# A change to a kernel

A Trainium2 kernel in raw Bass. Each change is traced through the code before it is run; then its result is given, and at the end why.

## The inputs

From the reference program:

~~~python
kernel_name = 'mk_decoder_preln_d1_seqx_r4_77c778'
~~~

The reference program's inputs, by name, type and shape:

~~~text
x: float32 [2, 1024, 256]
ctx_1024: float32 [2, 154, 256]
L0_attn_Wq: float32 [256, 256]
L0_attn_bq: float32 [256]
L0_attn_Wk: float32 [256, 256]
L0_attn_bk: float32 [256]
L0_attn_Wv: float32 [256, 256]
L0_attn_bv: float32 [256]
L0_xattn_g1: float32 [256]
L0_xattn_b1: float32 [256]
L0_xattn_g2: float32 [256]
L0_xattn_b2: float32 [256]
L0_xattn_Wq: float32 [256, 512]
L0_xattn_Wkv: float32 [256, 1024]
L0_xattn_Wout: float32 [512, 256]
L0_xattn_bout: float32 [256]
L0_ffn_Wr: float32 [256, 8]
L0_ffn_br: float32 [8]
L0_ffn_W1: float32 [8, 256, 256]
L0_ffn_b1: float32 [8, 256]
L0_ffn_W2: float32 [8, 256, 256]
L0_ffn_b2: float32 [8, 256]
~~~

## The kernel

This version passes the check below. Parts that the changes do not touch are left out, as marked.

~~~python
from contextlib import ExitStack
import concourse.bass as bass
from concourse import mybir
ALU = mybir.AluOpType
ACT = mybir.ActivationFunctionType
AX = mybir.AxisListType.X
F32 = mybir.dt.float32
F32R = mybir.dt.float32r
BF16 = mybir.dt.bfloat16
I32 = mybir.dt.int32
P = 128
B, S, D = 2, 1024, 256
M = 154
CT = 77
H, DH = 8, 64
E = 8
KB = D // P
TB = S // P
T = B * TB
N = B * S
CAP = N // E
REM = M - P
HG = 4
RK = HG * REM
NBLK = H + H // HG
HM = H * M
REC = D + 4
EPS = 1e-5
FAR = 4096.0
SIMG = [(0, 3), (3, 6), (6, 8)]
SLAB = 212800
OUT_SPLIT = 6
def at(off, n):
    return slice(off, off + n) if isinstance(off, int) else bass.ds(off, n)
def batch_of(t):
    return t // TB if isinstance(t, int) else (t >> 3).with_bounds(min_val=0, max_val=B - 1)
def known_zero(t):
    return isinstance(t, int) and t == 0
def build(nc, x, ctx_in, Wq, bq, Wk, bk, Wv, bv, g1, b1, g2, b2, WqX, Wkv, Wout, bout, Wr, br, W1, fb1, W2, fb2, out):
    X = x.rearrange("b (t p) d -> p (b t) d", p=P)
    OUT = out.rearrange("b s d -> (b s) d")
    slots = nc.dram_tensor("slots", [N, REC], F32)
    def row(v):
        return v.rearrange("(a n) -> a n", a=1)
    sizes = {F32: 4, F32R: 4, I32: 4, BF16: 2}
    with ExitStack() as whole:
        def sem(ctx, name):
            return ctx.enter_context(nc.semaphore(name))
        slab = whole.enter_context(nc.sbuf_tensor("slab", [P, SLAB], mybir.dt.uint8))
        origin = nc.sbuf_base - SLAB
        def lay(start, things):
            made = []
            for name, shape, dt in things:
                n = sizes[dt]
                for k in shape[1:]:
                    n *= k
                start = (start + 31) // 32 * 32
                made.append(nc.alloc_sbuf_tensor_at(name, shape, dt, offset=origin + start))
                start += n
            assert start <= SLAB, (start, SLAB)
            return made, start
        ps = whole.enter_context(nc.psum_tensor("ps", [P, 8, 512], F32))
# ... lines 63 to 68 left out
        KW_AT = end = (end + 31) // 32 * 32
        (KWh, KWl), end = lay(end, [(f"KW{s}", [P, B * KB * HM], F32R) for s in "hl"])
        VW_AT = end
        (VWh, VWl), end = lay(end, [(f"VW{s}", [P, B * NBLK * D], F32R) for s in "hl"])
        XR_AT = end
        (xr,), end = lay(end, [("xr", [P, T * D], F32)])
        XT_AT = end
        (xhTh, xhTl), end = lay(end, [(f"xhT{s}", [P, B * KB * S], F32R) for s in "hl"])
        V_AT = end
        (Vh, Vl), TEMP = lay(end, [(f"V{s}", [P, T * D], F32R) for s in "hl"])
        xr3 = xr[:].rearrange("p (t c) -> p t c", c=D)
        ROW = 4 * D
# ... lines 81 to 105 left out
        with ExitStack() as ph:
# ... lines 107 to 110 left out
            Q = {n: sem(ph, "a_" + n) for n in names}
# ... lines 112 to 127 left out
            VWG = [(0, 2), (1, 3), (4, 6), (5, 7)]
# ... lines 129 to 195 left out
                def rstd(c):
                    pool.wait_ge(Q["xvar"], 2 * c + 2)
                    g.tensor_tensor(xrs[:, 4 * c:4 * c + 4], xmv[:, 4 * c:4 * c + 4, 1], mhalf[:], ALU.pow).then_inc(Q["xrstd"], 1)
                    pool.wait_ge(Q["xrstd"], c + 1)
                def split_lo(n):
                    hi, raw, lo = splits[n][1:]
                    pool.wait_ge(Q["split_hi"], n + 1)
                    g.tensor_tensor(lo, raw, hi.bitcast(F32), ALU.subtract).then_inc(Q["split_done"], 1)
                def values_of_rest():
                    pool.wait_ge(Q["rem_zero"], 2)
                    pool.wait_ge(Q["unit_lo"], number[("kv", 7)] + 1)
                    made = 0
                    for src, dst in ((vTh, vremh), (vTl, vreml)):
                        for h in range(HG):
                            r, c = slice(64 * (h % 2), 64 * (h % 2) + 64), REM * h
                            g.tensor_copy(dst[r, :, h // 2:4:2, c:c + REM],
                                          src[r, h // 2:4:2, :].rearrange("p j (b m) -> p b j m", b=B)[:, :, :, P:M].bitcast(F32)).then_inc(Q["rem_done"], 1)
                            made += 1
                            pool.wait_ge(Q["rem_done"], made)
                def add_bv(c):
                    if c == 0:
                        pool.wait_ge(Q["bv_ld"], 16)
                    pool.wait_ge(Q["xh_done"], 4 * c + 4)
                    xc = xr3[:, 4 * c:4 * c + 4, :]
                    g.tensor_tensor(xc, xc, bvb[:].rearrange("p (a d) -> p a d", a=1).broadcast_to([P, 4, D]), ALU.add).then_inc(Q["bv_done"], 1)
# ... lines 221 to 248 left out
                def split_high(n):
                    ld, hi, raw = splits[n][:3]
                    act.wait_ge(Q[ld], 16)
                    a(hi, raw, ACT.Copy).then_inc(Q["split_hi"], 1)
# ... lines 253 to 283 left out
            def _(dve):
                v = nc.vector
                def x_stats(tiles):
                    for t in tiles:
# ... lines 288 to 291 left out
                        if t % 4 == 3:
# ... lines 293 to 295 left out
                            dve.wait_ge(Q["xstat"], 8 * c + 8)
                            v.tensor_scalar(xmv[:, 4 * c:t + 1, 1], xmv[:, 4 * c:t + 1, 1], EPS, None, ALU.add).then_inc(Q["xvar"], 1)
                            v.tensor_scalar(xnm[:, 4 * c:t + 1], xmv[:, 4 * c:t + 1, 0], -1.0, None, ALU.mult).then_inc(Q["xvar"], 1)
                def unit_low(q):
                    dve.wait_ge(Q["unit_hi"], number[q] + 1)
                    src, hi, lo = pieces(q)
                    v.tensor_tensor(lo, src, hi.bitcast(F32), ALU.subtract).then_inc(Q["unit_lo"], 1)
# ... lines 303 to 308 left out
                dve.wait_ge(Q["cstat"], 8)
                v.tensor_scalar(cmv[:, :, 1], cmv[:, :, 1], EPS, None, ALU.add).then_inc(Q["cvar"], 1)
                x_stats(range(4))
                unit_low(("at", 0))
                unit_low(("at", 1))
                dve.wait_ge(Q["crstd"], 1)
                for a in range(4):
                    v.tensor_scalar(ctx_n[:, a, :], ctx_n[:, a, :], cmv[:, a, 0:1], crs[:, a:a + 1],
                                    ALU.subtract, ALU.mult).then_inc(Q["cz"], 1)
                dve.wait_ge(Q["bias_ld"], 32)
                for n, (w, bias, to) in enumerate(((wqr[:, 0, :], bkb, wqbk[:, 0:1]), (wqr[:, 1, :], bkb, wqbk[:, 1:2]),
                                                   (wkr[:, 0, :], bqb, cb[:, 0:1]), (wkr[:, 1, :], bqb, cb[:, 1:2]),
                                                   (bqb[:], bkb, qk[:]))):
                    v.tensor_tensor_reduce(prod[:, n, :], w, bias[:], 1.0, 0.0, ALU.mult, ALU.add, to).then_inc(Q["dots_done"], 1)
                dve.wait_ge(Q["dots_done"], 5)
                for q in items:
# ... lines 325 to 343 left out
                    elif kind == "V":
                        dve.wait_ge(Q["v_hi"], t + 1)
                        c = slice(t * D, (t + 1) * D)
                        v.tensor_tensor(Vl[:, c], ps[:, 2 + t % 2, 0:D], Vh[:, c].bitcast(F32), ALU.subtract)
                        v.tensor_tensor(u[:, t:t + 1], ps[:, 2 + t % 2, D:D + 1], qk[:], ALU.add).then_inc(Q["v_lo"], 1)
                    else:
                        unit_low(q)
            @block.tensor
            def _(pe):
                def product(o, a, b, first=True, last=True):
                    nc.tensor.matmul(o, a[0], b[0], start=first, stop=False)
                    nc.tensor.matmul(o, a[0], b[1], start=False, stop=False)
                    return nc.tensor.matmul(o, a[1], b[0], start=False, stop=last)
# ... lines 357 to 416 left out
                for q in items:
                    t = q[1]
                    if q[0] == "T":
# ... lines 420 to 422 left out
                        for k in range(KB):
                            last = nc.tensor.transpose(ps[:, t % 2, k * P:(k + 1) * P], xh[:, t % 2, k * P:(k + 1) * P], ident[:])
                        last.then_inc(Q["xt_mm"], 1)
                    elif q[0] == "V":
                        pe.wait_ge(Q["xt_lo"], t + 1)
# ... lines 428 to 436 left out
                    else:
                        unit(q)
        def keep_warm(n):
            for _ in range(n):
                nc.tensor.matmul(ps[:, 0, 0:P], ones[:], ones[:], start=True, stop=True)
        PSC = D ** -0.5
        P2SC = DH ** -0.5
        with ExitStack() as ph:
# ... lines 445 to 486 left out
            Q = {n: sem(ph, n) for n in names}
            holes = [KW_AT, KW_AT + 4 * B * KB * HM, VW_AT, VW_AT + 4 * B * NBLK * D,
                     XT_AT, XT_AT + 4 * B * KB * S, V_AT, V_AT + 4 * T * D]
            W = {}
# ... lines 491 to 499 left out
            SPLIT = {T - 1: (4, 0), T: (3, 0), T + 1: (3, 2), T + 2: (2, 2)}
# ... lines 501 to 512 left out
            def rec_of(t):
                return rec_last if isinstance(t, int) and t == T - 1 else rec
            def idx_of(t):
                return idx_last if isinstance(t, int) and t == T - 1 else idx
            def p2_of(t):
                return (P2z, P2rz) if isinstance(t, int) and t == T - 1 else (P2, P2r)
            def p2t_of(t):
                return (P2Thz, P2Tlz) if isinstance(t, int) and t == T - 1 else (P2Th, P2Tl)
            def piece(i, part):
                e, n = order[i]
                return W[n, part, e // (E // 2)][:, e % (E // 2), :]
            block = ph.enter_context(nc.Block())
            BIG = ps[:].rearrange("p b n -> p (b n)")
            def bank(i):
                return ps[:, i, :]
            def out_bank(t):
                return bank(6 if isinstance(t, int) and t == T - 1 else 3)
            def z3_bank(t):
                return bank(5 if isinstance(t, int) and t == T - 1 else 4)
            def score_bank(t):
                return 6 if isinstance(t, int) and t == 1 else 1
            def r3_of(t):
                return r3s[t - (T - 4) if isinstance(t, int) and t > T - 4 else 0]
            LOOP = (5, T - 1)
            def slots_of(eng, slot, first):
                for s in range(first, LOOP[0]):
                    slot(s, s % 2)
                with eng.Fori(*LOOP, 2) as s:
                    slot(s, 1)
                    slot(s + 1, 0)
                slot(LOOP[1], 1)
            def pairs(t):
                return t // 2 + 1 if isinstance(t, int) else (t >> 1) + 1
            def live(t):
                return not isinstance(t, int) or 0 <= t < T
# ... lines 548 to 554 left out
                def rows_out(t):
                    sp.wait_ge(Q["rec_x"], t + 1)
                    sp.dma_start(OUT[at(t * P, P), :], rec_of(t)[:, 0:D]).then_inc(Q["x2_out"], 16)
# ... lines 558 to 570 left out
            def _(pe):
                def mm(o, a, b, first=False, last=False):
                    return nc.tensor.matmul(o, a, b, start=first, stop=last)
                def product(o, a, b, first=True, last=True):
                    mm(o, a[0], b[0], first)
                    mm(o, a[0], b[1])
                    return mm(o, a[1], b[0], False, last)
                def project(t):
                    if not isinstance(t, int) or t >= 2:
                        pe.wait_ge(Q["tp_lo"], 2 * (t - 1))
                    t_even = t if isinstance(t, int) else t.with_bounds(min_val=LOOP[0] + 1, max_val=T - 2)
                    for k in range(KB):
                        for d in range(KB):
                            o = at(batch_of(t) * ((KB - 1) * S) + d * S + t_even * P, 2 * P)
                            last = product(bank(4)[:, k * 2 * P:(k + 1) * 2 * P], (Ah[:, d, k * P:(k + 1) * P], Al[:, d, k * P:(k + 1) * P]),
                                           (xhTh[:, o], xhTl[:, o]), d == 0, d == KB - 1)
                    last.then_inc(Q["g_mm"], 1)
                def p_turn(t):
                    pe.wait_ge(Q["p_done"], t + 1)
                    if isinstance(t, int) and t + 1 >= T:
                        pe.wait_ge(Q["g_lo"], T // 2)
                    else:
                        pe.wait_ge(Q["g_lo"], pairs(t + 1))
                    if not isinstance(t, int) or t >= 3:
                        pe.wait_ge(Q["x2_done"], t - 2)
                    for n in range(TB):
                        last = nc.tensor.transpose(BIG[:, (3 * 4 + n) * P:(3 * 4 + n + 1) * P], Pr[:, n * P:(n + 1) * P], ident[:])
                        if n % 4 == 3:
                            last.then_inc(Q["tp_mm"], 1)
                def p2_turn(t):
                    pe.wait_ge(Q["x1_done"], T if isinstance(t, int) and t + 2 > T else t + 2)
                    pe.wait_ge(Q["p_done"], T if isinstance(t, int) and t + 3 > T else t + 3)
                    for n in range(NBLK):
                        if n % 4 == 0:
                            pe.wait_ge(Q["p2_done"], 3 * t + n // 4 + 1)
                        if n < H:
                            src, rows = p2_of(t)[0][:, n * M:n * M + P], P
                        else:
                            h = (n - H) * HG
                            src = p2_of(t)[1][:, h:h + HG, :].rearrange("p h m -> p (h m)")
                            rows = RK
                        last = nc.tensor.transpose(BIG[0:rows, n * P:(n + 1) * P], src, ident[:])
                        if n % 4 == 3 or n == NBLK - 1:
                            last.then_inc(Q["t2_mm"], 1)
                def sim(t):
                    pe.wait_ge(Q["xn_lo"], t + 1)
                    b = batch_of(t)
                    for g in range(3):
                        if g == 2 and (not isinstance(t, int) or t >= 3):
# ... lines 620 to 628 left out
                def z3_turn(t):
                    pe.wait_ge(Q["z3_done"], t + 1)
                    pe.wait_ge(Q["tp_lo"], 2 * T if isinstance(t, int) and t + 4 > T else 2 * (t + 4))
                    for k in range(KB):
                        d = slice(k * P, (k + 1) * P)
                        last = nc.tensor.transpose(z3_bank(t)[:, d], z3[:, d], ident[:])
                    last.then_inc(Q["zt3_mm"], 1)
                def pv(t):
                    b = batch_of(t)
                    for n in range(TB):
                        if n % 4 == 0:
                            pe.wait_ge(Q["tp_lo"], 2 * t + n // 4 + 1)
                        if n == 0 and (not isinstance(t, int) or t >= 2):
                            pe.wait_ge(Q["t2_lo"], 3 * (t - 1) - 2)
                        c = slice(n * P, (n + 1) * P)
                        o = at((b * TB + n) * D, D)
                        last = product(bank(0)[:, 0:D], (PTh[:, c], PTl[:, c]), (Vh[:, o], Vl[:, o]), n == 0, n == TB - 1)
                    last.then_inc(Q["pv_mm"], 1)
                def logits(t):
                    if known_zero(t):
                        pe.wait_ge(Q["par_ld"], 80)
                    pe.wait_ge(Q["zt3_sb"], t + 1)
                    for k in range(KB):
                        last = mm(z3_bank(t)[:, 0:E], z3T[:, k * P:(k + 1) * P], wr[:, k, :], k == 0, k == KB - 1)
                    last.then_inc(Q["lg_mm"], 1)
                def scores(t, odd):
                    pe.wait_ge(Q["g_lo"], pairs(t))
                    if not isinstance(t, int) or t >= 3:
                        pe.wait_ge(Q["t2_lo"], 3 * (t - 2) if not isinstance(t, int) or t - 2 <= T else 3 * T)
                    b = batch_of(t)
                    c = slice(odd * P, (odd + 1) * P)
                    for h in range(2):
                        for k in range(KB):
                            o = at((b * KB + k) * S + h * 512, 512)
                            last = product(bank(score_bank(t) + h), (GTh[:, k, c], GTl[:, k, c]), (xhTh[:, o], xhTl[:, o]), k == 0, k == KB - 1)
                    last.then_inc(Q["s_mm"], 1)
                def count(t, sim_tile):
                    pe.wait_ge(Q["oh_done"], t + 1)
                    pe.wait_ge(Q["exp2"], 3 * T if isinstance(sim_tile, int) and sim_tile >= T else 3 * sim_tile + 3)
                    mm(bank(7)[:, 0:E], tri[:], oh[:], True, False)
                    mm(bank(7)[:, 0:E], ones[:], racc[:], False, True).then_inc(Q["cnt_mm"], 1)
                def outp(t, blocks):
                    b = batch_of(t)
                    o_bank = out_bank(t)
                    p2h, p2l = p2t_of(t)
                    for n in blocks:
                        if n == 0:
                            pe.wait_ge(Q["tp_lo"], 2 * T if isinstance(t, int) and t + 3 > T else 2 * (t + 3))
                        if n % 4 == 0:
                            pe.wait_ge(Q["t2_lo"], 3 * t + n // 4 + 1)
                        rows = P if n < H else RK
                        c = slice(n * P, (n + 1) * P)
                        o = at((b * NBLK + n) * D, D)
                        last = product(o_bank[:, 0:D], (p2h[0:rows, c], p2l[0:rows, c]), (VWh[0:rows, o], VWl[0:rows, o]),
                                       n == 0, n == NBLK - 1)
                    if NBLK - 1 in blocks:
                        last.then_inc(Q["out_mm"], 1)
                def z_turn(t):
                    pe.wait_ge(Q["zn_done"], t + 1)
                    if not known_zero(t):
                        pe.wait_ge(Q["exp2"], 3 * (t - 1) + 1)
                    for k in range(KB):
                        d = slice(k * P, (k + 1) * P)
                        last = nc.tensor.transpose(bank(5)[:, d], zn[:, d], ident[:])
                    last.then_inc(Q["zt_mm"], 1)
# ... lines 694 to 728 left out
                pv(1)
                sim(0)
                scores(2, 0)
                z_turn(1)
                slots_of(pe, slot, 3)
                p2_turn(T - 3)
                p_turn(T - 1)
                sim(T - 2)
                z3_turn(T - 4)
                pv(T - 1)
                logits(T - 4)
                outp(T - 3, range(NBLK))
                z_turn(T - 1)
                count(T - 4, T - 2)
                sim(T - 1)
                p2_turn(T - 2)
                z3_turn(T - 3)
                logits(T - 3)
                count(T - 3, T - 1)
                outp(T - 2, range(4))
                p2_turn(T - 1)
                outp(T - 2, range(4, NBLK))
                outp(T - 1, range(NBLK))
                z3_turn(T - 2)
                logits(T - 2)
                z3_turn(T - 1)
                logits(T - 1)
                count(T - 2, T)
                count(T - 1, T)
                keep_warm(40)
            @block.scalar
            def _(act):
                a = nc.scalar.activation
                def p_hi(t):
                    for h in range(2):
                        act.wait_ge(Q["tp_mm"], 2 * t + h + 1)
                        a(PTh[:, h * 512:(h + 1) * 512], bank(3 + h), ACT.Copy).then_inc(Q["tp_hi"], 1)
                def p2_hi(t):
                    for g in range(3):
                        act.wait_ge(Q["t2_mm"], 3 * t + g + 1)
                        rows, n = (P, 512) if g < 2 else (RK, 256)
                        a(p2t_of(t)[0][0:rows, g * 512:g * 512 + n], bank(g)[0:rows, 0:n], ACT.Copy).then_inc(Q["t2_hi"], 1)
                def exp2(t):
                    for g in range(3):
                        act.wait_ge(Q["nb2_done"], 3 * t + g + 1)
                        for n in range(*SIMG[g]):
                            o = (n - SIMG[g][0]) * M
                            last = a(p2_of(t)[0][:, n * M:(n + 1) * M], bank(5 + g)[:, o:o + M], ACT.Exp, bias=nb2[:, n:n + 1], scale=P2SC,
                                     accum_out=ss2[:, n:n + 1])
                        last.then_inc(Q["exp2"], 1)
                def record(t):
                    if not known_zero(t) and rec_of(t) is rec:
                        act.wait_ge(Q["scattered"], 16 * t)
                        act.wait_ge(Q["x2_out"], 16 * t)
                    act.wait_ge(Q["mv3_done"], t + 1)
                    a(rec_of(t)[:, 0:D + 1], x2s[:, 0:D + 1], ACT.Copy).then_inc(Q["rec_x"], 1)
                def gate(t):
                    act.wait_ge(Q["nmx3_done"], t + 1)
                    if not known_zero(t):
                        act.wait_ge(Q["gate_done"], t)
                    a(e8, lg, ACT.Exp, bias=nmx3, scale=1.0, accum_out=se).then_inc(Q["e8_done"], 1)
                def exps(t):
                    act.wait_ge(Q["s_nb"], t + 1)
                    if not known_zero(t):
                        act.wait_ge(Q["tp_mm"], 2 * t)
                        act.wait_ge(Q["rs_done"], t)
                    o = score_bank(t) * 512
                    a(Pr[:], BIG[:, o:o + S], ACT.Exp, bias=nb, scale=PSC, accum_out=ssum).then_inc(Q["p_done"], 1)
                def xn_hi(t):
                    act.wait_ge(Q["zt_mm"], t + 1)
                    a(xnTh[:], bank(5)[:, 0:D], ACT.Copy).then_inc(Q["xn_hi"], 1)
                def g_hi(t):
                    act.wait_ge(Q["g_mm"], pairs(t))
                    for k in range(KB):
                        last = a(GTh[:, k, :], bank(4)[:, k * 2 * P:(k + 1) * 2 * P], ACT.Identity, bias=cb[:, k:k + 1], scale=1.0)
                    last.then_inc(Q["g_hi"], 1)
                def weights_hi(s):
                    for share in shares[s]:
                        for i in share:
                            e, n = order[i]
                            act.wait_ge(w_ld[n, e // (E // 2)], 16)
                            a(piece(i, 0), piece(i, 2), ACT.Copy).then_inc(w_hi, 1)
# ... lines 811 to 856 left out
            def _(pool):
# ... lines 858 to 860 left out
                pool.wait_ge(Q["const_c"], 2)
                g.tensor_scalar(desc[:], q8, -1.0, float(E), ALU.mult, ALU.add).then_inc(Q["const_c"], 1)
                g.tensor_scalar(base[:], q8, float(CAP), 0.0, ALU.mult, ALU.add).then_inc(Q["const_c"], 1)
                last_row = pool.to_reg(N - 1)
                pool.wait_ge(Q["par_ld"], 80)
                def affine(t):
                    pool.wait_ge(Q["v1_done"], t + 1)
                    g.tensor_tensor(r1, v1, mhalf[:, 0:1], ALU.pow).then_inc(Q["r1_done"], 1)
                    pool.wait_ge(Q["z_done"], t + 1)
                    g.tensor_tensor(zn[:], zn[:], g1b[:], ALU.mult).then_inc(Q["zg_done"], 1)
                    pool.wait_ge(Q["zg_done"], t + 1)
                    g.tensor_tensor(zn[:], zn[:], b1b[:], ALU.add).then_inc(Q["zn_done"], 1)
                def residual(t):
                    g.tensor_tensor(xr[:, at(t * D, D)], x1s[:], boutb[:], ALU.add).then_inc(Q["xb_done"], 1)
                def norm(t):
                    pool.wait_ge(Q["rs2_done"], t + 1)
                    p2, p2r = p2_of(t)
                    p3 = p2[:].rearrange("p (h m) -> p h m", h=H)
                    r3d = rs2.rearrange("p (h a) -> p h a", a=1)
                    for h in (slice(0, H // 2), slice(H // 2, H)):
                        g.tensor_tensor(p3[:, h, 0:P], p3[:, h, 0:P], r3d[:, h, :].broadcast_to([P, H // 2, P]), ALU.mult).then_inc(Q["p2_done"], 1)
                    g.tensor_tensor(p2r[:], p3[:, :, P:M], r3d.broadcast_to([P, H, REM]), ALU.mult).then_inc(Q["p2_done"], 1)
                def scatter(t):
                    pool.wait_ge(Q["idx_done"], t + 1)
                    pool.wait_ge(Q["token_set"], t + 1)
                    pool.nop(nofuse=True)
                    g.indirect_dma_start(out=slots[:, :], out_offset=bass.IndirectOffsetOnAxis(ap=idx_of(t)[:], axis=0),
                                         in_=rec_of(t)[:], in_offset=None, bounds_check=last_row,
                                         oob_is_err=False, engine_sem=Q["idx_read"]).then_inc(Q["scattered"], 16)
                def rstd3(t):
                    pool.wait_ge(Q["v3_done"], t + 1)
                    g.tensor_tensor(r3_of(t), v3, mhalf[:, 0:1], ALU.pow).then_inc(Q["r3_done"], 1)
                def weights_lo(s):
                    for i in shares[s][0]:
                        pool.wait_ge(w_hi, i + 1)
                        g.tensor_tensor(piece(i, 1), piece(i, 2), piece(i, 0).bitcast(F32), ALU.subtract).then_inc(w_pool, 1)
                def slot(s, odd):
                    if live(s - 1):
                        affine(s - 1)
                    if live(s - 2):
                        norm(s - 2)
                    if live(s - 1):
                        residual(s - 1)
                    if live(s - 4):
                        scatter(s - 4)
                    if live(s - 3):
                        rstd3(s - 3)
# ... lines 908 to 925 left out
            def _(dve):
                v = nc.vector
                def p_lo(t):
                    for h in range(2):
                        dve.wait_ge(Q["tp_hi"], 2 * t + h + 1)
                        c = slice(h * 512, (h + 1) * 512)
                        v.tensor_tensor(PTl[:, c], bank(3 + h), PTh[:, c].bitcast(F32), ALU.subtract).then_inc(Q["tp_lo"], 1)
                    v.reciprocal(rs, ssum).then_inc(Q["rs_done"], 1)
                def x2_p2lo(t, p):
                    def p2_lo(g):
                        if live(p):
                            dve.wait_ge(Q["t2_hi"], 3 * p + g + 1)
                            rows, n = (P, 512) if g < 2 else (RK, 256)
                            c = slice(g * 512, g * 512 + n)
                            p2h, p2l = p2t_of(p)
                            v.tensor_tensor(p2l[0:rows, c], bank(g)[0:rows, 0:n], p2h[0:rows, c].bitcast(F32), ALU.subtract).then_inc(Q["t2_lo"], 1)
                    if live(t):
                        dve.wait_ge(Q["out_mm"], t + 1)
                        dve.wait_ge(Q["xb_done"], t + 1)
                        if not known_zero(t):
                            dve.wait_ge(Q["rec_x"], t)
                            dve.wait_ge(Q["z3_done"], t)
                        v.tensor_tensor(x2s[:, 0:D], out_bank(t)[:, 0:D], xr[:, at(t * D, D)], ALU.add).then_inc(Q["x2_done"], 1)
                        dve.wait_ge(Q["x2_done"], t + 1)
                        dve.nop(nofuse=True)
                        v.bn_stats(st3, x2s[:, 0:D]).then_inc(Q["st3_done"], 1)
                    p2_lo(0)
                    if live(t):
                        dve.wait_ge(Q["st3_done"], t + 1)
                        dve.nop(nofuse=True)
                        v.bn_aggr(x2s[:, D:D + 2], st3).then_inc(Q["mv3_done"], 1)
                    p2_lo(1)
                    if live(t):
                        dve.wait_ge(Q["mv3_done"], t + 1)
                        v.tensor_scalar(v3, x2s[:, D + 1:D + 2], EPS, None, ALU.add).then_inc(Q["v3_done"], 1)
                    p2_lo(2)
                def max2(t):
                    for g in range(3):
                        dve.wait_ge(Q["sim_mm"], 3 * t + g + 1)
                        h0, h1 = SIMG[g]
                        v.tensor_reduce(mx2[:, h0:h1], bank(5 + g)[:, 0:(h1 - h0) * M].rearrange("p (h m) -> p h m", m=M), AX,
                                        ALU.max).then_inc(Q["max2"], 1)
                        dve.wait_ge(Q["max2"], 3 * t + g + 1)
                        v.tensor_scalar(nb2[:, h0:h1], mx2[:, h0:h1], -P2SC, None, ALU.mult).then_inc(Q["nb2_done"], 1)
                def z3t_copy(t):
                    dve.wait_ge(Q["zt3_mm"], t + 1)
                    v.tensor_copy(z3T[:], z3_bank(t)[:, 0:D]).then_inc(Q["zt3_sb"], 1)
                def x1_route1(t, r):
                    if live(t):
                        dve.wait_ge(Q["pv_mm"], t + 1)
                        dve.wait_ge(Q["rs_done"], t + 1)
                        if not known_zero(t):
                            dve.wait_ge(Q["xb_done"], t)
                        v.scalar_tensor_tensor(out=x1s[:], in0=bank(0)[:, 0:D], scalar=rs, in1=xr[:, at(t * D, D)], op0=ALU.mult,
                                               op1=ALU.add).then_inc(Q["x1_done"], 1)
                    if live(r):
                        if known_zero(r):
                            dve.wait_ge(Q["par_ld"], 80)
                        dve.wait_ge(Q["lg_mm"], r + 1)
                        v.tensor_tensor(lg, z3_bank(r)[:, 0:E], brb[:], ALU.add).then_inc(Q["lg_done"], 1)
                    if live(t):
                        dve.wait_ge(Q["x1_done"], t + 1)
                        dve.nop(nofuse=True)
                        v.bn_stats(st1, x1s[:]).then_inc(Q["st1_done"], 1)
                    if live(r):
                        dve.wait_ge(Q["lg_done"], r + 1)
                        v.tensor_reduce(mx3, lg, AX, ALU.max).then_inc(Q["mx3_done"], 1)
                    if live(t):
                        dve.wait_ge(Q["st1_done"], t + 1)
                        dve.nop(nofuse=True)
                        v.bn_aggr(mv1, st1).then_inc(Q["mv1_done"], 1)
                    if live(r):
                        dve.wait_ge(Q["mx3_done"], r + 1)
                        v.tensor_scalar(nmx3, mx3, -1.0, None, ALU.mult).then_inc(Q["nmx3_done"], 1)
                    if live(t):
                        dve.wait_ge(Q["mv1_done"], t + 1)
                        v.tensor_scalar(v1, mv1[:, 1:2], 1.0 + EPS, EPS * EPS, ALU.mult, ALU.add).then_inc(Q["v1_done"], 1)
                def zee(t):
                    dve.wait_ge(Q["r1_done"], t + 1)
                    if not known_zero(t):
                        dve.wait_ge(Q["zt_mm"], t)
                    v.tensor_scalar(zn[:], x1s[:], mv1[:, 0:1], r1, ALU.subtract, ALU.mult).then_inc(Q["z_done"], 1)
                def recip2(t):
                    dve.wait_ge(Q["exp2"], 3 * t + 3)
                    v.reciprocal(rs2, ss2).then_inc(Q["rs2_done"], 1)
                def route2(t):
                    dve.wait_ge(Q["e8_done"], t + 1)
                    v.scalar_tensor_tensor(out=w8, in0=e8, scalar=1.0, in1=desc[:], op0=ALU.is_ge, op1=ALU.mult).then_inc(Q["w8_done"], 1)
                    dve.wait_ge(Q["rec_x"], t + 1)
                    v.tensor_copy(rec_of(t)[:, REC - 1:REC].bitcast(I32), tokens[:, at(t, 1)]).then_inc(Q["token_set"], 1)
                    gt = rec_of(t)[:, D + 2:D + 3]
                    v.reciprocal(gt, se).then_inc(Q["gate_done"], 1)
                    dve.wait_ge(Q["w8_done"], t + 1)
                    v.tensor_reduce(wm, w8, AX, ALU.max).then_inc(Q["wm_done"], 1)
                    dve.wait_ge(Q["wm_done"], t + 1)
                    v.tensor_scalar(oh[:], w8, wm, None, ALU.is_equal).then_inc(Q["oh_done"], 1)
                    dve.wait_ge(Q["gate_done"], t + 1)
                    v.tensor_tensor(rec_of(t)[:, D + 1:D + 2], r3_of(t), gt, ALU.mult).then_inc(Q["rg_done"], 1)
                def smax(t):
                    dve.wait_ge(Q["s_mm"], t + 1)
                    o = score_bank(t) * 512
                    v.tensor_reduce(mx, BIG[:, o:o + S], AX, ALU.max).then_inc(Q["s_max"], 1)
                    dve.wait_ge(Q["s_max"], t + 1)
                    ut = u[:, at(t, 1)]
                    v.tensor_tensor(sh, mx, ut, ALU.add).then_inc(Q["s_sh"], 1)
                    dve.wait_ge(Q["s_sh"], t + 1)
                    v.tensor_scalar(nb, sh, ut, -PSC, ALU.subtract, ALU.mult).then_inc(Q["s_nb"], 1)
                def place(t):
                    dve.wait_ge(Q["cnt_mm"], t + 1)
                    cnt = bank(7)[:, 0:E]
                    v.tensor_scalar(far, cnt, float(CAP), FAR, ALU.is_ge, ALU.mult).then_inc(Q["far_done"], 1)
                    v.tensor_tensor(pb, cnt, base[:], ALU.add).then_inc(Q["pb_done"], 1)
                    v.tensor_tensor(racc[:], racc[:], oh[:], ALU.add).then_inc(Q["racc_done"], 1)
                    dve.wait_ge(Q["far_done"], t + 1)
                    dve.wait_ge(Q["pb_done"], t + 1)
                    v.tensor_tensor(far, far, pb, ALU.add).then_inc(Q["q1_done"], 1)
                    dve.wait_ge(Q["q1_done"], t + 1)
                    v.tensor_tensor(far, far, oh[:], ALU.mult).then_inc(Q["q2_done"], 1)
                    dve.wait_ge(Q["q2_done"], t + 1)
                    v.tensor_reduce(slot_at, far, AX, ALU.add).then_inc(Q["slot_done"], 1)
                    dve.wait_ge(Q["slot_done"], t + 1)
                    dve.wait_ge(Q["rg_done"], t + 1)
                    dve.wait_ge(Q["racc_done"], t + 1)
                    if not known_zero(t):
                        dve.wait_ge(Q["idx_read"], t)
                    v.tensor_copy(idx_of(t)[:], slot_at).then_inc(Q["idx_done"], 1)
                def xn_lo(t):
                    dve.wait_ge(Q["xn_hi"], t + 1)
                    v.tensor_tensor(xnTl[:], bank(5)[:, 0:D], xnTh[:].bitcast(F32), ALU.subtract).then_inc(Q["xn_lo"], 1)
                def g_lo(t):
                    dve.wait_ge(Q["g_hi"], pairs(t))
                    for k in range(KB):
                        last = v.scalar_tensor_tensor(out=GTl[:, k, :], in0=bank(4)[:, k * 2 * P:(k + 1) * 2 * P], scalar=cb[:, k:k + 1],
                                                      in1=GTh[:, k, :].bitcast(F32), op0=ALU.add, op1=ALU.subtract)
                    last.then_inc(Q["g_lo"], 1)
                def zee3(t):
                    dve.wait_ge(Q["r3_done"], t + 1)
                    v.tensor_scalar(z3[:], x2s[:, 0:D], x2s[:, D:D + 1], r3_of(t), ALU.subtract, ALU.mult).then_inc(Q["z3_done"], 1)
                def weights_lo(s):
                    for i in shares[s][1]:
                        dve.wait_ge(w_hi, i + 1)
                        v.tensor_tensor(piece(i, 1), piece(i, 2), piece(i, 0).bitcast(F32), ALU.subtract)
                def head(s):
                    x2_p2lo(s - 4, s - 3)
                    if live(s - 4):
                        zee3(s - 4)
                    p_lo(s - 1)
                    max2(s - 2)
                    if live(s - 4):
                        z3t_copy(s - 4)
                def rest(s, odd):
                    x1_route1(s - 1, s - 4)
                    recip2(s - 2)
                    zee(s - 1)
                    if live(s - 4):
                        route2(s - 4)
                    smax(s)
                    if live(s - 4):
                        place(s - 4)
                    xn_lo(s - 1)
                    if odd and live(s + 1):
                        g_lo(s + 1)
# ... lines 1088 to 1116 left out
                p_lo(T - 1)
                max2(T - 2)
                z3t_copy(T - 4)
                x1_route1(T - 1, T - 4)
                recip2(T - 2)
                zee(T - 1)
                route2(T - 4)
                x2_p2lo(T - 3, T)
                xn_lo(T - 1)
                zee3(T - 3)
                place(T - 4)
                weights_lo(T)
                max2(T - 1)
                z3t_copy(T - 3)
                recip2(T - 1)
                x1_route1(T, T - 3)
                x2_p2lo(T, T - 2)
                route2(T - 3)
                place(T - 3)
                weights_lo(T + 1)
                x2_p2lo(T, T - 1)
                weights_lo(T + 2)
                x2_p2lo(T - 2, T)
                zee3(T - 2)
                x2_p2lo(T - 1, T)
                z3t_copy(T - 2)
                zee3(T - 1)
                x1_route1(T, T - 2)
                z3t_copy(T - 1)
                route2(T - 2)
                x1_route1(T, T - 1)
                place(T - 2)
                route2(T - 1)
                place(T - 1)
        with ExitStack() as ph:
            things = [("nm", [P, E, 2], F32), ("b1c", [P, E * KB], F32)]
            for j in range(2):
                things += [(f"xg{j}", [P, 2, D], F32), (f"dTh{j}", [P, KB, CAP], F32R), (f"dTl{j}", [P, KB, CAP], F32R),
                           (f"hf{j}", [P, KB, CAP], F32), (f"hTh{j}", [P, KB, CAP], F32R), (f"hTl{j}", [P, KB, CAP], F32R),
                           (f"res{j}", [P, 2, D], F32)]
            (nm, b1c, *by_parity), _ = lay(TEMP, things)
            xg, dTh, dTl, hf, hTh, hTl, res = zip(by_parity[:7], by_parity[7:])
            rec = []
            for half in range(2):
                made, _ = lay(VW_AT + 4 * D * NBLK * (2 * half + 1), [(f"rec{e}", [P, 2, REC], F32) for e in range(4 * half, 4 * half + 4)])
                rec += made
            rec_ld = [sem(ph, f"rec_ld{e}") for e in range(E)]
            token_out = [sem(ph, f"token_out{j}") for j in range(2)]
            names = "b1_mm b1_done nm_done xg_done xt_mm dt_hi dt_lo h_mm hf_done ht_hi ht_lo o_mm t_done res_done".split()
            R = {n: sem(ph, "e_" + n) for n in names}
            block = ph.enter_context(nc.Block())
            def steps(slot):
                for s in range(E + 1):
                    slot(s)
            def here(e):
                return 0 <= e < E
            def w_of(n, e):
                return [W[n, part, e // (E // 2)][:, e % (E // 2), :] for part in range(2)]
            @block.sync
            def _(sp):
                for e in range(0, E, 2):
                    sp.dma_start(rec[e][:], slots[e * CAP:(e + 1) * CAP, :].rearrange("(i p) c -> p i c", p=P)).then_inc(rec_ld[e], 16)
            @block.tensor
            def _(pe):
                def product(o, a, b, first, last):
                    nc.tensor.matmul(o, a[0], b[0], start=first, stop=False)
                    nc.tensor.matmul(o, a[0], b[1], start=False, stop=False)
                    return nc.tensor.matmul(o, a[1], b[0], start=False, stop=last)
                pe.wait_ge(b1_ld, 16)
                nc.tensor.transpose(ps[:, 6, 0:E * KB], b1rows[:], ident[0:E * KB, 0:E * KB]).then_inc(R["b1_mm"], 1)
                def first(e):
                    j = e % 2
                    wh, wl = w_of(0, e)
                    pe.wait_ge(R["dt_lo"], e + 1)
                    if e >= 2:
                        pe.wait_ge(R["hf_done"], e - 1)
                    for f in range(KB):
                        for k in range(KB):
                            c = slice(k * D + f * P, k * D + (f + 1) * P)
                            last = product(ps[:, 2 + j, f * CAP:(f + 1) * CAP], (wh[:, c], wl[:, c]),
                                           (dTh[j][:, k, :], dTl[j][:, k, :]), k == 0, k == KB - 1)
                    last.then_inc(R["h_mm"], 1)
                def turn(e):
                    j = e % 2
                    pe.wait_ge(R["xg_done"], 2 * e + 2)
                    if e >= 2:
                        pe.wait_ge(R["dt_lo"], e - 1)
                    for k in range(KB):
                        for i in range(2):
                            o = k * CAP + i * P
                            last = nc.tensor.transpose(ps[:, j, o:o + P], xg[j][:, i, k * P:(k + 1) * P], ident[:])
                    last.then_inc(R["xt_mm"], 1)
                def second(e):
                    j = e % 2
                    wh, wl = w_of(1, e)
                    pe.wait_ge(R["ht_lo"], e + 1)
                    if e >= 2:
                        pe.wait_ge(R["t_done"], 2 * e - 2)
                    for i in range(2):
                        for f in range(KB):
                            c, w = slice(i * P, (i + 1) * P), slice(f * D, (f + 1) * D)
                            last = product(ps[:, 4 + 2 * i + j, 0:D], (hTh[j][:, f, c], hTl[j][:, f, c]), (wh[:, w], wl[:, w]),
                                           f == 0, f == KB - 1)
                        last.then_inc(R["o_mm"], 1)
                def slot(s):
                    if here(s):
                        first(s)
                    if here(s + 2):
                        turn(s + 2)
                    if here(s - 1):
                        second(s - 1)
                keep_warm(48)
                turn(0)
                turn(1)
                steps(slot)
            @block.scalar
            def _(act):
                a = nc.scalar.activation
                for e in range(1, E, 2):
                    act.dma_start(rec[e][:], slots[e * CAP:(e + 1) * CAP, :].rearrange("(i p) c -> p i c", p=P)).then_inc(rec_ld[e], 16)
                def gated(e):
                    act.wait_ge(R["nm_done"], e + 1)
                    if e >= 2:
                        act.wait_ge(R["xt_mm"], e - 1)
                    for i in range(2):
                        a(xg[e % 2][:, i, :], rec[e][:, i, 0:D], ACT.Identity, bias=nm[:, e, i:i + 1],
                          scale=rec[e][:, i, D + 1:D + 2]).then_inc(R["xg_done"], 1)
                def turned(e):
                    act.wait_ge(R["xt_mm"], e + 1)
                    a(dTh[e % 2][:], ps[:, e % 2, :].rearrange("p (k c) -> p k c", k=KB), ACT.Copy).then_inc(R["dt_hi"], 1)
                def slot(s):
                    j = s % 2
                    if here(s):
                        act.wait_ge(R["h_mm"], s + 1)
                        for f in range(KB):
                            last = a(hf[j][:, f, :], ps[:, 2 + j, f * CAP:(f + 1) * CAP], ACT.Relu,
                                     bias=b1c[:, s * KB + f:s * KB + f + 1], scale=1.0)
                        last.then_inc(R["hf_done"], 1)
                        act.wait_ge(R["hf_done"], s + 1)
                        a(hTh[j][:], hf[j][:], ACT.Copy).then_inc(R["ht_hi"], 1)
                    if here(s + 2):
                        turned(s + 2)
                    if here(s + 3):
                        gated(s + 3)
                gated(0)
                gated(1)
                act.wait_ge(R["b1_mm"], 1)
                a(b1c[:], ps[:, 6, 0:E * KB], ACT.Copy).then_inc(R["b1_done"], 1)
                turned(0)
                gated(2)
                turned(1)
                act.wait_ge(R["b1_done"], 1)
                steps(slot)
            @block.vector
            def _(dve):
                v = nc.vector
                def shift(e):
                    dve.wait_ge(rec_ld[e], 16)
                    v.scalar_tensor_tensor(out=nm[:, e, :], in0=rec[e][:, :, D], scalar=-1.0, in1=rec[e][:, :, D + 1],
                                           op0=ALU.mult, op1=ALU.mult).then_inc(R["nm_done"], 1)
                def turned(e):
                    j = e % 2
                    dve.wait_ge(R["dt_hi"], e + 1)
                    v.tensor_tensor(dTl[j][:], ps[:, j, :].rearrange("p (k c) -> p k c", k=KB), dTh[j][:].bitcast(F32),
                                    ALU.subtract).then_inc(R["dt_lo"], 1)
                def slot(s):
                    if here(s):
                        j = s % 2
                        dve.wait_ge(R["ht_hi"], s + 1)
                        v.tensor_tensor(hTl[j][:], hf[j][:], hTh[j][:].bitcast(F32), ALU.subtract).then_inc(R["ht_lo"], 1)
                    if here(s + 2):
                        turned(s + 2)
                    if here(s - 1):
                        e, j = s - 1, (s - 1) % 2
                        if e == 0:
                            dve.wait_ge(b2_ld, 16)
                        if e >= 2:
                            dve.wait_ge(token_out[j], 32 * (e // 2))
                        for i in range(2):
                            r = rec[e][:, i, :]
                            dve.wait_ge(R["o_mm"], 2 * e + i + 1)
                            v.tensor_tensor(res[j][:, i, :], ps[:, 4 + 2 * i + j, 0:D], b2r[:, e * D:(e + 1) * D], ALU.add).then_inc(R["t_done"], 1)
                            dve.wait_ge(R["t_done"], 2 * e + i + 1)
                            v.scalar_tensor_tensor(out=res[j][:, i, :], in0=res[j][:, i, :], scalar=r[:, D + 2:D + 3], in1=r[:, 0:D],
                                                   op0=ALU.mult, op1=ALU.add).then_inc(R["res_done"], 1)
                for e in range(E):
                    shift(e)
                    if e in (3, 5):
                        turned((e - 3) // 2)
                steps(slot)
            @block.gpsimd
            def _(pool):
                g = nc.gpsimd
                last_row = pool.to_reg(N - 1)
                for e in range(E):
                    for i in range(2):
                        pool.wait_ge(R["res_done"], 2 * e + i + 1)
                        tok = rec[e][:].bitcast(I32)[:, i, REC - 1:REC]
                        g.indirect_dma_start(out=OUT, out_offset=bass.IndirectOffsetOnAxis(ap=tok, axis=0),
                                             in_=res[e % 2][:, i, :], in_offset=None, bounds_check=last_row,
                                             oob_is_err=False).then_inc(token_out[e % 2], 16)
                for j in range(2):
                    pool.wait_ge(token_out[j], 16 * E)
_INS = ["x", "ctx_1024", "L0_attn_Wq", "L0_attn_bq", "L0_attn_Wk", "L0_attn_bk", "L0_attn_Wv", "L0_attn_bv", "L0_xattn_g1",
        "L0_xattn_b1", "L0_xattn_g2", "L0_xattn_b2", "L0_xattn_Wq", "L0_xattn_Wkv", "L0_xattn_Wout", "L0_xattn_bout",
        "L0_ffn_Wr", "L0_ffn_br", "L0_ffn_W1", "L0_ffn_b1", "L0_ffn_W2", "L0_ffn_b2"]
def kernel(**inputs):
# ... lines 1324 to 1328 left out
    for name in _INS:
        a = np.ascontiguousarray(inputs[name])
        arrays[f"in_{name}"] = a
        args.append(nc.dram_tensor(f"in_{name}", a.shape, mybir.dt.from_np(a.dtype), kind="ExternalInput").ap())
    args.append(nc.dram_tensor("out_rows", (B, S, D), F32, kind="ExternalOutput").ap())
# ... lines 1334 to 1337 left out
~~~

## The check

Each version is built for the chip and then run in the instruction-level simulator with its race detector on. The run must end, and the outputs must be finite and agree with the reference within bounds. A version can fail by a data race, a semaphore race, a deadlock, NaN or inf, wrong values, a read of memory that it has not written, or a refusal by the build. The simulator fills memory that was never written with NaN and refuses most reads of bytes that still belong to an earlier tile. The race detector takes semaphore waits and drains, with what follows from them, as order. Queue order serves between TensorE's matmuls and transposes, except in the row-tile case below; on another engine it does not order a compute instruction's write after an earlier compute instruction's read, whatever the distance. It also counts as data races, when nothing orders them, two engines on one PSUM bank and 32-partition quadrant, reads included; two matmuls from different row tiles of one tiling mode into one bank and quadrant; and two Pool instructions in which different Q7 cores both read or both write the same 16 partitions, the cores being counted from each operand's start partition. A wait on an engine's compute instruction covers its earlier compute instructions. Most reads of SBUF or PSUM bytes last written under another tensor's name are refused, padding included.

## Change 1, to the kernel above

~~~diff
--- before.py
+++ after.py
@@ -744,9 +744,9 @@
                 p2_turn(T - 2)
                 z3_turn(T - 3)
                 logits(T - 3)
-                count(T - 3, T - 1)
                 outp(T - 2, range(4))
                 p2_turn(T - 1)
+                count(T - 3, T - 1)
                 outp(T - 2, range(4, NBLK))
                 outp(T - 1, range(NBLK))
                 z3_turn(T - 2)
@@ -1132,9 +1132,9 @@
                 x1_route1(T, T - 3)
                 x2_p2lo(T, T - 2)
                 route2(T - 3)
-                place(T - 3)
                 weights_lo(T + 1)
                 x2_p2lo(T, T - 1)
+                place(T - 3)
                 weights_lo(T + 2)
                 x2_p2lo(T - 2, T)
                 zee3(T - 2)
@@ -1225,7 +1225,7 @@
                         turn(s + 2)
                     if here(s - 1):
                         second(s - 1)
-                keep_warm(48)
+                keep_warm(72)
                 turn(0)
                 turn(1)
                 steps(slot)
~~~

### Trace

1. Hunks in order, with T = 16.
   - PE: `count(13, 15)` moves from before `outp(14, range(4))` to after `p2_turn(15)`. It touches bank 7 and the waits on `oh_done` and `exp2`, and increments `cnt_mm`.
   - DVE: `place(13)` moves behind `weights_lo(17)` and `x2_p2lo(16, 15)`. It touches bank 7, `far`, `pb`, `racc`, `slot_at` and `idx`.
   - PE, last phase: `keep_warm(72)` replaces 48; it writes bank 0, columns 0:128.

2. Does `place(13)` still see the right data? It reads `oh` from `route2(13)`. The next writer, `route2(14)`, stands much later on DVE. `racc` is read by `count(13)`, and `place(13)` waits `cnt_mm >= 14` before updating it. The count order 13, 14, 15 is kept, so the values hold.

3. Is bank 7 free for the later count? `count(13, 15)` waits `exp2 >= 3*15+3 = 48`, so every exp read of banks 5 to 7 is over. `outp(15)` uses bank 6, `z3_turn(15)` bank 5 and `z3_turn(14)` bank 4. Bank 7 is untouched by them.

4. Is there a cycle? DVE reaches `x2_p2lo(16, 15)` before `place(13)` and waits `t2_hi` 46 to 48, which needs ACT `p2_hi(15)`. ACT `record(14)` waits `scattered >= 224`, which includes scatter 13. That record also needs `mv3_done` 15 from `x2_p2lo(14, 16)`, which already stood after `x2_p2lo(16, 15)`. The passing order therefore forces `p2_hi(15)` before `record(14)` on ACT. No cycle arises there.

5. On Pool, `slot(s)` calls `norm(s - 2)` before `scatter(s - 4)`: for s = 17, norm 15 comes before scatter 13. If the omitted tail keeps that order, `p2_turn(15)` gets `p2_done` 46 to 48 without needing `place(13)`. The tail lines (908 to 925) are left out, so this is not certain.

6. Which waits left the front of `p2_turn(15)`? The moved count held `pe.wait_ge(Q["oh_done"], t + 1)`, that is `oh_done >= 14`, and `exp2 >= 48`. `oh_done` 14 comes from `route2(13)`, which DVE issues after `x2_p2lo(16, 14)`. A wait on an engine's compute instruction covers its earlier compute instructions, so this wait also covered `p2_lo(0)`, `p2_lo(1)` and `p2_lo(2)` of tile 14.

7. Does something else cover them? `p2_turn(15)` transposes n = 0..3 into bank 0, n = 4..7 into bank 1 and n = 8, 9 into bank 2. Tile 14 used the same banks. Its DVE reads are `bank(g)[0:rows, 0:n]`, with `t2_lo` reaching 43, 44 and 45 for g = 0, 1, 2.
   - `outp(14, range(4))` meets `n % 4 == 0` only at n = 0, so it waits `t2_lo >= 3*14+0+1 = 43`. Bank 0 is covered; banks 1 and 2 are not.
   - `outp(14, range(4, NBLK))`, with waits 44 and 45, stands after `p2_turn(15)`.

8. The waits inside `p2_turn(15)` are `x1_done >= 16`, `p_done >= 16` and `p2_done >= 46, 47, 48`. `x1_done` 16 comes from `x1_route1(15, 12)`, earlier on DVE. `p2_done` comes from `norm(15)`, which waits `rs2_done >= 16`, set by `recip2(15)`. DVE issues `recip2(15)` and then `x1_route1(16, 13)` before `x2_p2lo(16, 14)`. None of these implies `t2_lo` 44.

9. Could earlier PE waits help? `logits(13)` waits `zt3_sb >= 14` from `z3t_copy(13)`, placed before `recip2(15)`. `z3_turn(13)` waits `z3_done >= 14` from `zee3(13)`, earlier still. `tp_lo >= 32` comes from `p_lo(15)`. Pool's `w_hi` waits follow ACT, not the DVE subtraction. None closes it.

10. In the old order the chain was `p2_lo(2)` of tile 14, then `route2(13)`, then `oh_done` 14, then `count(13)`, then `p2_turn(15)`. In the new order the PE write of bank 1 (n = 4) has no order against the DVE `v.tensor_tensor(p2l[0:rows, c], bank(g)...` for g = 1, and likewise bank 2. The PSUM notes in the Trainium skill say that a TensorE write and a VectorE access on one bank and quadrant collide and must be guarded by a semaphore. This is a write after read across engines, and also a bank conflict.

11. `keep_warm(72)` adds 24 matmuls to bank 0. `turn(0)` later writes that bank on the same engine in queue order, and the same call with 48 stood at that point. It only lengthens the run and introduces no new reader.

12. Weighing: the value flow and the last phase hold, and a deadlock would need an omitted Pool tail contrary to `slot`. The missing order on banks 1 and 2 holds whatever the timing, since the detector takes only semaphore order. Forecast: a data race between `p2_turn(15)` and the `p2_lo` reads of tile 14.

Verdict before the run: it fails with a data race (chance of passing: 6 in 100).

### Result

The version failed with a data race.

~~~text
PsumBankConflict: PSUM bank conflict (core 0): PE WRITE(ps) and the earlier Activation READ(ps) both use PSUM bank 1, partitions 0-31, and nothing orders them: the earlier instruction is Activation instruction #367 and engine PE is only synchronized with Activation instructions through #366.
Prior Instruction I-3425 : ACT Activation wait:S[t2_mm]>=44 out=[dt.float32r@P2Th_1177_set+512:[[1280, 128], [1, 512]]] in=[dt.float32@ps_set+512:[[4096, 128], [1, 512]], 0, 1, 0] func=ActivationFunctionType.Copy  update:S[t2_hi]++1
Current Instruction I-2968 :  PE Matmult wait:S[p2_done]>=47 out=[dt.float32@ps_set+512:[[4096, 128], [1, 128]]] in=[dt.float32@ident_49_set:[[128, 128], [1, 128]], dt.float32@P2_last_1210_set+616:[[1232, 128], [1, 128]]] start_tensor_calc=True stop_tensor_calc=True is_transpose=True tile_size=(128, 128) tile_position=(0, 0) 
~~~

## Trying a fix

Steps 6 to 10 found it: I-2968 is `p2_turn(15)` at n = 4; I-3425 is `p2_hi(14)` at g = 1, the ACT read before the named DVE one. PE knows ACT through #366 only. `t2_lo >= 45` before `p2_turn(15)` covers both readers on banks 1 and 2.

~~~diff
--- before.py
+++ after.py
@@ -746,4 +746,5 @@
                 logits(T - 3)
                 outp(T - 2, range(4))
+                pe.wait_ge(Q["t2_lo"], 3 * (T - 1))
                 p2_turn(T - 1)
                 count(T - 3, T - 1)
~~~

The count 45 comes from `p2_lo(2)` of tile 14, which follows its own `t2_hi` wait, so ACT and DVE reads of banks 0 to 2 precede the transposes. `x2_p2lo(16, 14)` needs only `p2_turn(14)` and `logits(13)`, already issued, so the wait adds no cycle. A deadlock through the left-out Pool tail is unlikely: I-2968 names `p2_done >= 47`, so `norm(15)` likely ran without `place(13)`. A hidden second race is the remaining risk. Chance of passing: 90 in 100.

The patched version passed the check.

The run confirms that the wait closes the race and that the check finds no second fault behind it; it was not run on a chip. The patch cures the fault and keeps all three hunks. It holds bank 0's transposes for banks 1 and 2; waits at n = 4 and n = 8 would free them. The forecast's "needs only `p2_turn(14)` and `logits(13)`" is false: `recip2(15)` earlier on DVE waits `exp2 >= 48`. That count needs `sim(15)`, which PE also issues before `p2_turn(15)`. The Pool argument is an inference about left-out lines, and the claim of no cycle rests on the left-out Activation tail as well; the pass bears out both in the simulator.

## Why change 1 failed

The deciding rule is a semaphore guard per bank and quadrant, from the Trainium skill's PSUM page and the check. Before the change, `oh_done >= 14` in `count(13, 15)` kept `p2_turn(15)` after tile 14's DVE reads of banks 1 and 2; each `p2_lo` waits `t2_hi`, so that wait covered the Activation copies too. The change moved it behind `p2_turn(15)`.

On a chip the pair is unordered too: overlap raises `PSUM_COLLISION`, by the Trainium skill's PSUM page, and a write landing first gives the copy tile 15's data. Whether the timing ever overlaps is not run.

The trace in hindsight. The forecast of a data race was right. Steps 6 to 8 decided it: the lost `oh_done >= 14`, the remaining `t2_lo` 43, and no other wait implying 44. The trace named the DVE readers of banks 1 and 2. The message names an Activation reader, which the same lost chain covered through `t2_hi` and which the trace did not mention.

Step 5 rested on the left-out Pool tail. The patched version keeps the moved calls and the longer `keep_warm`, so its pass settles the deadlock doubt of step 5 and bears out steps 4 and 11, for the simulator. Step 12's "only semaphore order" is too narrow: the check also takes drains, and queue order between TensorE's matmuls and transposes, except in the row-tile case, but neither orders this pair.

To carry over. When a call that holds waits is moved later on an engine's queue, list every access on the other engines that those waits covered, directly or through further waits. Then check that each instruction now in front of the call is still ordered against the accesses it conflicts with; in PSUM, any two accesses by different engines to one bank and quadrant conflict, reads included.
